# GLU hidden-state low half moved from the vector engine to GpSimd, with GpSimd's norm, zeroing and rotary work interleaved into the GLU steps

A Trainium2 kernel in raw Bass, reviewed for correctness before it was run.

## The reference

~~~python
import numpy as np
import jax
import jax.numpy as jnp
def _softmax(x, axis=-1):
    return jax.nn.softmax(x, axis=axis)
def _gelu(x):
    return jax.nn.gelu(x, approximate=True)
def _silu(x):
    return jax.nn.silu(x)
def _sigmoid(x):
    return jax.nn.sigmoid(x)
def _layernorm(x, axis=-1, eps=1e-05):
    m = jnp.mean(x, axis=axis, keepdims=True)
    v = jnp.var(x, axis=axis, keepdims=True)
    return (x - m) / jnp.sqrt(v + eps)
def _scatter_add(tgt, idx, src, axis=0):
    return tgt.at[idx].add(src)
def _segment_sum(src, seg, n):
    return jax.ops.segment_sum(src, seg, n)
kernel_name = 'mk_macaron_d2_jaxref_r8_ed6a13'
def setup_inputs(seed: int=0):
    np.random.seed(seed)
    _w = jnp.asarray
    def _L0_attn_setup():
        import jax, jax.numpy as jnp
        import numpy as np
        B, S, D = (2, 256, 256)
        H, KVH, DH = (16, 4, 128)
        WIN = 128
        THETA = 10000.0
        def _rotate_half(t):
            half = t.shape[-1] // 2
            return jnp.concatenate([-t[..., half:], t[..., :half]], axis=-1)
        def _rope_tables(seq_len, head_dim, theta, dtype):
            inv_freq = 1.0 / theta ** (jnp.arange(0, head_dim, 2, dtype=jnp.float32) / head_dim)
            freqs = jnp.arange(seq_len, dtype=jnp.float32)[:, None] * inv_freq[None, :]
            cos = jnp.repeat(jnp.cos(freqs), 2, axis=-1).astype(dtype)
            sin = jnp.repeat(jnp.sin(freqs), 2, axis=-1).astype(dtype)
            return (cos[None, :, None, :], sin[None, :, None, :])
        key = jax.random.key(seed)
        ks = jax.random.split(key, 5)
        return {'x': jax.random.normal(ks[0], (B, S, D), dtype=jnp.float32), 'Wq': jax.random.normal(ks[1], (H * DH, D), dtype=jnp.float32) * 0.02, 'Wk': jax.random.normal(ks[2], (KVH * DH, D), dtype=jnp.float32) * 0.02, 'Wv': jax.random.normal(ks[3], (KVH * DH, D), dtype=jnp.float32) * 0.02, 'Wo': jax.random.normal(ks[4], (D, H * DH), dtype=jnp.float32) * 0.02}
    _L0_attn_in = _L0_attn_setup()
    def _L0_ffn_setup():
        import jax, jax.numpy as jnp
        import numpy as np
        HIDDEN = 256
        INTER = 1024
        BATCH, LOCAL_SEQ = (2, 512)
        key = jax.random.key(seed)
        k1, k2, k3 = jax.random.split(key, 3)
        h_shard = jax.random.normal(k1, (BATCH, LOCAL_SEQ, HIDDEN), dtype=jnp.float32)
        w_gate_up = jax.random.normal(k2, (2 * INTER, HIDDEN), dtype=jnp.float32) * 0.02
        w_down = jax.random.normal(k3, (HIDDEN, INTER), dtype=jnp.float32) * 0.02
        return {'h_shard': h_shard, 'w_gate_up': w_gate_up, 'w_down': w_down}
    _L0_ffn_in = _L0_ffn_setup()
    def _L1_attn_setup():
        import jax, jax.numpy as jnp
        import numpy as np
        ROPE_THETA = 10000.0
        def _apply_rope(x, theta=ROPE_THETA):
            L, d_k = (x.shape[-2], x.shape[-1])
            inv_freq = 1.0 / theta ** (jnp.arange(0, d_k, 2, dtype=jnp.float32) / d_k)
            ang = jnp.arange(L, dtype=jnp.float32)[:, None] * inv_freq[None, :]
            ang = jnp.repeat(ang, 2, axis=-1)
            xr = x.reshape(x.shape[:-1] + (d_k // 2, 2))
            rot = jnp.stack((-xr[..., 1], xr[..., 0]), axis=-1).reshape(x.shape)
            return x * jnp.cos(ang) + rot * jnp.sin(ang)
        key = jax.random.key(seed)
        k1, k2, k3 = jax.random.split(key, 3)
        B, L, D = (2, 256, 256)
        std_qkv = np.sqrt(2.0 / (D + 3 * D)).astype(np.float32)
        std_o = np.sqrt(2.0 / (D + D)).astype(np.float32)
        return {'x': jax.random.normal(k1, (B, L, D), dtype=jnp.float32), 'W_qkv': jax.random.normal(k2, (3 * D, D), dtype=jnp.float32) * std_qkv, 'W_o': jax.random.normal(k3, (D, D), dtype=jnp.float32) * std_o}
    _L1_attn_in = _L1_attn_setup()
    def _L1_ffn_setup():
        import jax, jax.numpy as jnp
        import numpy as np
        B, S, H = (2, 128, 256)
        E, K = (8, 2)
        I = 176
        IS = 704
        WSCALE = 0.02
        key = jax.random.key(seed)
        ks = jax.random.split(key, 9)
        f32 = jnp.float32
        return {'hidden_states': jax.random.normal(ks[0], (B, S, H), dtype=f32), 'gate_w': jax.random.normal(ks[1], (E, H), dtype=f32) * WSCALE, 'w_gate': jax.random.normal(ks[2], (E, H, I), dtype=f32) * WSCALE, 'w_up': jax.random.normal(ks[3], (E, H, I), dtype=f32) * WSCALE, 'w_down': jax.random.normal(ks[4], (E, I, H), dtype=f32) * WSCALE, 'sw_gate': jax.random.normal(ks[5], (H, IS), dtype=f32) * WSCALE, 'sw_up': jax.random.normal(ks[6], (H, IS), dtype=f32) * WSCALE, 'sw_down': jax.random.normal(ks[7], (IS, H), dtype=f32) * WSCALE, 'shared_gate_w': jax.random.normal(ks[8], (H, 1), dtype=f32) * WSCALE}
    _L1_ffn_in = _L1_ffn_setup()
    _d = {'L0_attn_x': _L0_attn_in['x'], 'L0_attn_Wq': _L0_attn_in['Wq'], 'L0_attn_Wk': _L0_attn_in['Wk'], 'L0_attn_Wv': _L0_attn_in['Wv'], 'L0_attn_Wo': _L0_attn_in['Wo'], 'L0_ffn_w_gate_up': _L0_ffn_in['w_gate_up'], 'L0_ffn_w_down': _L0_ffn_in['w_down'], 'L1_attn_W_qkv': _L1_attn_in['W_qkv'], 'L1_attn_W_o': _L1_attn_in['W_o'], 'L1_ffn_gate_w': _L1_ffn_in['gate_w'], 'L1_ffn_w_gate': _L1_ffn_in['w_gate'], 'L1_ffn_w_up': _L1_ffn_in['w_up'], 'L1_ffn_w_down': _L1_ffn_in['w_down'], 'L1_ffn_sw_gate': _L1_ffn_in['sw_gate'], 'L1_ffn_sw_up': _L1_ffn_in['sw_up'], 'L1_ffn_sw_down': _L1_ffn_in['sw_down'], 'L1_ffn_shared_gate_w': _L1_ffn_in['shared_gate_w']}
    _x0 = _d['L0_attn_x']
    _d['L0_attn_x'] = jax.random.normal(jax.random.fold_in(jax.random.key(seed), 1), (4, 256, 256), dtype=_x0.dtype)
    del _x0
    return _d
def reference(L0_attn_x, L0_attn_Wq, L0_attn_Wk, L0_attn_Wv, L0_attn_Wo, L0_ffn_w_gate_up, L0_ffn_w_down, L1_attn_W_qkv, L1_attn_W_o, L1_ffn_gate_w, L1_ffn_w_gate, L1_ffn_w_up, L1_ffn_w_down, L1_ffn_sw_gate, L1_ffn_sw_up, L1_ffn_sw_down, L1_ffn_shared_gate_w):
    def _L0_attn_ref(x, Wq, Wk, Wv, Wo):
        import jax, jax.numpy as jnp
        import numpy as np
        B, S, D = (2, 256, 256)
        H, KVH, DH = (16, 4, 128)
        WIN = 128
        THETA = 10000.0
        def _rotate_half(t):
            half = t.shape[-1] // 2
            return jnp.concatenate([-t[..., half:], t[..., :half]], axis=-1)
        def _rope_tables(seq_len, head_dim, theta, dtype):
            inv_freq = 1.0 / theta ** (jnp.arange(0, head_dim, 2, dtype=jnp.float32) / head_dim)
            freqs = jnp.arange(seq_len, dtype=jnp.float32)[:, None] * inv_freq[None, :]
            cos = jnp.repeat(jnp.cos(freqs), 2, axis=-1).astype(dtype)
            sin = jnp.repeat(jnp.sin(freqs), 2, axis=-1).astype(dtype)
            return (cos[None, :, None, :], sin[None, :, None, :])
        b, s, _ = x.shape
        q = (x @ Wq.T).reshape(b, s, H, DH)
        k = (x @ Wk.T).reshape(b, s, KVH, DH)
        v = (x @ Wv.T).reshape(b, s, KVH, DH)
        cos, sin = _rope_tables(s, DH, THETA, x.dtype)
        q = q * cos + _rotate_half(q) * sin
        k = k * cos + _rotate_half(k) * sin
        groups = H // KVH
        k = jnp.repeat(k, groups, axis=2)
        v = jnp.repeat(v, groups, axis=2)
        q = q.transpose(0, 2, 1, 3)
        k = k.transpose(0, 2, 1, 3)
        v = v.transpose(0, 2, 1, 3)
        scale = DH ** (-0.5)
        scores = jnp.einsum('bhqd,bhkd->bhqk', q, k) * scale
        iq = jnp.arange(s)[:, None]
        ik = jnp.arange(s)[None, :]
        mask = iq >= ik - WIN
        scores = jnp.where(mask[None, None, :, :], scores, jnp.float32(-jnp.inf).astype(scores.dtype))
        attn = jax.nn.softmax(scores, axis=-1)
        out = jnp.einsum('bhqk,bhkd->bhqd', attn, v)
        out = out.transpose(0, 2, 1, 3).reshape(b, s, H * DH)
        return out @ Wo.T
    def _L0_ffn_ref(h_shard, w_gate_up, w_down):
        import jax, jax.numpy as jnp
        import numpy as np
        HIDDEN = 256
        INTER = 1024
        BATCH, LOCAL_SEQ = (2, 512)
        batch, local_seq, hidden = h_shard.shape
        gate_up = jnp.einsum('bsh,oh->bso', h_shard, w_gate_up)
        gate, up = jnp.split(gate_up, 2, axis=-1)
        h = jax.nn.silu(gate) * up
        out = jnp.einsum('bsi,hi->bsh', h, w_down)
        return out
    def _L1_attn_ref(x, W_qkv, W_o):
        import jax, jax.numpy as jnp
        import numpy as np
        ROPE_THETA = 10000.0
        def _apply_rope(x, theta=ROPE_THETA):
            L, d_k = (x.shape[-2], x.shape[-1])
            inv_freq = 1.0 / theta ** (jnp.arange(0, d_k, 2, dtype=jnp.float32) / d_k)
            ang = jnp.arange(L, dtype=jnp.float32)[:, None] * inv_freq[None, :]
            ang = jnp.repeat(ang, 2, axis=-1)
            xr = x.reshape(x.shape[:-1] + (d_k // 2, 2))
            rot = jnp.stack((-xr[..., 1], xr[..., 0]), axis=-1).reshape(x.shape)
            return x * jnp.cos(ang) + rot * jnp.sin(ang)
        B, L, D = x.shape
        H = 16
        dh = D // H
        qkv = jnp.einsum('bld,ed->ble', x, W_qkv)
        q, k, v = jnp.split(qkv, 3, axis=-1)
        q = q.reshape(B, L, H, dh).transpose(0, 2, 1, 3)
        k = k.reshape(B, L, H, dh).transpose(0, 2, 1, 3)
        v = v.reshape(B, L, H, dh).transpose(0, 2, 1, 3)
        q = _apply_rope(q)
        k = _apply_rope(k)
        scale = 1.0 / np.sqrt(dh).astype(np.float32)
        att = jnp.einsum('bhqd,bhkd->bhqk', q, k) * scale
        causal = jnp.tril(jnp.ones((L, L), dtype=bool))
        att = jnp.where(causal, att, -jnp.inf)
        p = jax.nn.softmax(att, axis=-1)
        y = jnp.einsum('bhqk,bhkd->bhqd', p, v)
        y = y.transpose(0, 2, 1, 3).reshape(B, L, D)
        return jnp.einsum('bld,ed->ble', y, W_o)
    def _L1_ffn_ref(hidden_states, gate_w, w_gate, w_up, w_down, sw_gate, sw_up, sw_down, shared_gate_w):
        import jax, jax.numpy as jnp
        import numpy as np
        B, S, H = (2, 128, 256)
        E, K = (8, 2)
        I = 176
        IS = 704
        WSCALE = 0.02
        x = hidden_states
        logits = jnp.einsum('bsh,eh->bse', x, gate_w)
        probs = jax.nn.softmax(logits, axis=-1)
        top_w, top_i = jax.lax.top_k(probs, K)
        top_w = top_w / jnp.sum(top_w, axis=-1, keepdims=True)
        onehot = jax.nn.one_hot(top_i, E, dtype=x.dtype)
        combine = jnp.einsum('bsk,bske->bse', top_w, onehot)
        g = jnp.einsum('bsh,ehi->besi', x, w_gate)
        u = jnp.einsum('bsh,ehi->besi', x, w_up)
        h = jax.nn.silu(g) * u
        expert_out = jnp.einsum('besi,eih->besh', h, w_down)
        moe_out = jnp.einsum('besh,bse->bsh', expert_out, combine)
        sh = jax.nn.silu(x @ sw_gate) * (x @ sw_up)
        shared_out = sh @ sw_down
        shared_gate = jax.nn.sigmoid(x @ shared_gate_w)
        return moe_out + shared_out * shared_gate
    x = L0_attn_x
    x = x + 0.5 * _L0_ffn_ref(_layernorm(x, axis=-1), L0_ffn_w_gate_up, L0_ffn_w_down)
    x = x + _L0_attn_ref(_layernorm(x, axis=-1), L0_attn_Wq, L0_attn_Wk, L0_attn_Wv, L0_attn_Wo)
    x = x + 0.5 * _L0_ffn_ref(_layernorm(x, axis=-1), L0_ffn_w_gate_up, L0_ffn_w_down)
    x = x + 0.5 * _L1_ffn_ref(_layernorm(x, axis=-1), L1_ffn_gate_w, L1_ffn_w_gate, L1_ffn_w_up, L1_ffn_w_down, L1_ffn_sw_gate, L1_ffn_sw_up, L1_ffn_sw_down, L1_ffn_shared_gate_w)
    x = x + _L1_attn_ref(_layernorm(x, axis=-1), L1_attn_W_qkv, L1_attn_W_o)
    x = x + 0.5 * _L1_ffn_ref(_layernorm(x, axis=-1), L1_ffn_gate_w, L1_ffn_w_gate, L1_ffn_w_up, L1_ffn_w_down, L1_ffn_sw_gate, L1_ffn_sw_up, L1_ffn_sw_down, L1_ffn_shared_gate_w)
    return x
_drawn_inputs = setup_inputs
def setup_inputs(seed=0):
    import zlib
    import numpy as np
    out = dict(_drawn_inputs(seed))
    spreads = {}
    factors = {'L0_attn_Wq': 8.0,
     'L0_attn_Wk': 8.0,
     'L1_ffn_gate_w': 6.73,
     'L1_ffn_w_gate': 5.908,
     'L1_ffn_w_up': 5.846,
     'L1_ffn_w_down': 5.842,
     'L1_ffn_sw_gate': 4.041,
     'L1_ffn_sw_up': 4.018,
     'L1_ffn_sw_down': 4.016,
     'L1_ffn_shared_gate_w': 8.0}
    for name, (base, spread) in spreads.items():
        noise = np.random.default_rng([zlib.crc32(name.encode()), seed]).standard_normal(out[name].shape)
        drawn = base * np.exp(spread * noise) if base else spread * noise
        out[name] = jnp.asarray(drawn.astype(out[name].dtype))
    for name, factor in factors.items():
        out[name] = (out[name] * factor).astype(out[name].dtype)
    return out
~~~

## The kernel before

This version passed the check below.

Parts that the change does not touch are left out, as marked.

~~~python
import math
from contextlib import ExitStack
import concourse.bass as bass
from concourse import mybir
P = 128
D = 256
KD = D // P
NB = 4
S = 256
TOK = NB * S
TT = TOK // P
HALF = TOK // 2
TPH = HALF // P
UPH = 2
INTER = 1024
JF = INTER // P
E, I_EXP, I_SH = 8, 176, 704
JM = -(-(E * I_EXP + I_SH) // P)
GATES = E + 1
GLU = 3 * D
H0, KV0 = 16, 4
GRP = H0 // KV0
SC0 = P ** -0.5
NS0 = 2 * H0
RU = KV0 + H0
# ... lines 26 to 30 left out
EPS = 1e-5
SX = 2.0 ** 6
SW = 2.0 ** 10
SH = 2.0 ** 5
SQ = 2.0 ** 4
SP = 2.0 ** 10
SR = 2.0 ** 8
A_N, B_N, C_N, D_N = GLU + D, 4 * D, GLU, D
F32, F16, BF16 = mybir.dt.float32, mybir.dt.float16, mybir.dt.bfloat16
ALU = mybir.AluOpType
ACT = mybir.ActivationFunctionType
AX = mybir.AxisListType
PASSES = ((0, 0), (0, 1), (1, 0))
def macaron(nc, x_in, wa_in, wb_in, wc_in, wd_in, wg_in, rope0_in, rope1_in, mask_in, idf_in,
# ... lines 45 to 47 left out
    with ctx:
        def sb(name, shape, dt):
            return ctx.enter_context(nc.sbuf_tensor(name, shape, dt))
        def sem(name):
            return ctx.enter_context(nc.semaphore(name))
        WA = sb("WA", [P, A_N * (JF + 1)], F32)
        WB = sb("WB", [P, B_N * (JF + 1)], F32)
        WC = sb("WC", [P, C_N * (JM + 1)], F32)
        WD = WB[:, 0:D_N * 9]
# ... lines 57 to 60 left out
        WGR = sb("WGR", [P, KD, 16], F32)
        WGS = sb("WGS", [P, 2, KD, 16], F16)
        X = sb("X", [P, TT, D], F32)
        XT = sb("XT", [P, 2, KD, TOK], F16)
        XN = sb("XN", [P, 2, 2, D], F32)
        BST = sb("BST", [P, NB, 2, 6], F32)
        MV = sb("MV", [P, NB, 2, 2], F32)
        RSTD = sb("RSTD", [P, NB, 2, 2], F32)
        NHALF = sb("NHALF", [P, 2], F32)
# ... lines 70 to 73 left out
        KVR = sb("KVR", [P, NK0 + 2 * TT * KV0 * P], F16)
# ... lines 75 to 78 left out
        ARENA = sb("ARENA", [P, 3584], F32)
# ... lines 80 to 83 left out
        HH = ARENA[:, 0:1024].bitcast(F16).rearrange("p (a s n) -> p a s n", a=2, s=2)
# ... lines 85 to 87 left out
        RC = ARENA[:, 2048:2560].rearrange("p (a t e f) -> p a t e f", a=2, t=TPH, e=E)
        RL = ARENA[:, 2560:2624].rearrange("p (t n) -> p t n", t=TPH)
        RE = ARENA[:, 2624:3136].rearrange("p (a t n) -> p a t n", a=8, t=TPH)
        CMB = sb("CMB", [P, TPH, P], F16)
        CBT = sb("CBT", [P, 2, HALF], F16)
        ST = sb("ST", [P, 2, 4, 2], F32)
# ... lines 94 to 99 left out
        MASK = sb("MASK", [P, P], BF16)
        IDH = sb("IDH", [P, P], F16)
        IDB = sb("IDB", [P, P], BF16)
        IDF = sb("IDF", [P, P], F32)
        ZERO = sb("ZERO", [P, P], F16)
        SWT = sb("SWT", [P, 1], F32)
        LNSP = sb("LNSP", [P, 1], F32)
        LNSP2 = sb("LNSP2", [P, 1], F32)
        TRI = sb("TRI", [P, E, E], F32)
        SEL = sb("SEL", [P, JM * P], F16)
        PS = ctx.enter_context(nc.psum_tensor("PS", [P, 8, 512], F32))
        GATE, UP, COMB = (4, 7), 5, 6
        QB, OB = 4, 7
# ... lines 113 to 148 left out
        TILES = [JF, JF, JM, JM]
        STEPS = [0, 2 * JF, 4 * JF, 4 * JF + 2 * JM, 4 * JF + 4 * JM]
        GLU_TURN, GLU_OF = [0, 2, 3, 6], [0, 2, 3, 5]
        Y_SCALE = [0.5 / (SH * SW), 1.0 / (SQ * SW), 0.5 / (SH * SW), 0.5 / (SH * SW), 1.0 / (SQ * SW),
                   0.5 / (SH * SW)]
        TURNS = [(n, h) for n in range(5) for h in range(2)] + [(5, 0), (6, 0), (5, 1), (6, 1)]
        NORMS = [t for t in TURNS if t[0] != 5]
        ROUTED = [(3, 0), (3, 1), (6, 0), (6, 1)]
        def turn_count(n, u):
            return UPH * TURNS.index((n, u // UPH)) + u % UPH
        def norm_count(n, u):
            return UPH * NORMS.index((n, u // UPH)) + u % UPH
        def steps_before(f, hf):
            return STEPS[f] + hf * TILES[f]
        def y_ready(eng, phase, u):
            hf = u // UPH
            if phase in GLU_OF:
                f = GLU_OF.index(phase)
                eng.wait_ge(down_done, steps_before(f, hf) + TILES[f])
            elif phase == 1:
                eng.wait_ge(proj_done, NS0 * hf + NS0 - 1 + u % UPH)
            else:
                eng.wait_ge(proj1_done, u + 1)
# ... lines 172 to 184 left out
        W_ALL = 5 * JF + 1
# ... lines 186 to 190 left out
        def wait_split(eng, count):
            eng.wait_ge(w_lo, count)
            eng.wait_ge(w_lo_pool, count)
        def splits(f, hf, j):
            if (f, hf) == (0, 0):
# ... lines 196 to 205 left out
        HOSTED = {(0, 0): (0, 1), (0, 1): (1, 0), (1, 0): (2, 1), (1, 1): (3, 0), (2, 0): (3, 1),
                  (2, 1): (4, 0), (3, 0): (6, 1), (3, 1): None}
        def run_glu(eng, f, hf, step, side, tile=None):
            if (f, hf) == (2, 1):
                for j in range(3):
# ... lines 211 to 231 left out
        def lagged(i, x, k, n):
            if isinstance(i, int) and not 0 <= 4 * i + x - k < 4 * n:
                return None
            return (i - 1 if x < k else i), (x - k) % 4
        P0, P1 = H0 // 2, H1 // 4
        N_CONST = 3
        ROUTE_STEPS = 14
        def half_of(q, hf):
            return slice(hf * HALF, (hf + 1) * HALF)
        def odd_bank(hf):
            return 2 * (1 - hf)
# ... lines 243 to 246 left out
        def turned_bank(hf):
            return 6 if hf else 0
        def place(hf, i):
            return i % 2 if hf else 1
        def pt1_part(a, s, i):
# ... lines 252 to 257 left out
        def _(sp):
# ... lines 259 to 266 left out
            sp.dma_start(WA[:, 5 * A_N:], wa_in[:, 4 * A_N:]).then_inc(dma_a[4], 16)
            sp.dma_start(WB[:, B_N:], wb_in).then_inc(dma_b[0], 16)
            sp.dma_start(WC[:, C_N:9 * C_N], wc_in[:, 0:8 * C_N]).then_inc(dma_c[0], 16)
            sp.dma_start(WC[:, 9 * C_N:], wc_in[:, 8 * C_N:]).then_inc(dma_c[1], 16)
            sp.wait_ge(proj_done, 2 * NS0)
            sp.dma_start(WD[:, D_N:], wd_in).then_inc(dma_d, 16)
            for u in range(NB):
                sp.wait_ge(x_sum, 5 * NB + u + 1)
                sp.dma_start(o3[:, 2 * u:2 * u + 2, :], X[:, 2 * u:2 * u + 2, :]).then_inc(dma_out, 16)
            sp.wait_ge(dma_out, 16 * NB)
        @block.gpsimd
        def _(pool):
            pl = nc.gpsimd
            pl.memset(ZERO[:, :], 0.0).then_inc(zeroed, 1)
            pl.memset(NHALF[:, :], -0.5).then_inc(zeroed, 1)
            pl.memset(LNSP[:, :], math.log(SP)).then_inc(zeroed, 1)
            pl.memset(SEL[:, :], 0.0).then_inc(zeroed, 1)
            pl.memset(CMB[:, :, :], 0.0).then_inc(zeroed, 1)
            pl.memset(SWT[:, :], SW).then_inc(zeroed, 1)
            pool.wait_ge(zeroed, 6)
            pl.dma_start(SEL[0:32, :], sel_in).then_inc(dma_sel, 16)
            def turn(n, hf):
                for u in range(UPH * hf, UPH * hf + UPH):
                    c = norm_count(n, u)
                    pool.wait_ge(bn_done, 2 * c + 2)
                    pl.tensor_scalar(RSTD[:, u, 0, :], MV[:, u, :, 1], SX ** -2, EPS * SX ** -2,
                                     ALU.mult, ALU.add).then_inc(var_scaled, 1)
                    pool.wait_ge(var_scaled, c + 1)
                    pl.tensor_tensor(RSTD[:, u, 1, :], RSTD[:, u, 0, :], NHALF[:, :],
                                     ALU.pow).then_inc(rstd_done, 1)
            def split(c, raw, hi, lo, back):
                r = share(raw, 1)
                pool.wait_ge(w_hi, c + 1)
                pl.tensor_tensor(r, r, SWT[:, :].broadcast_to(list(r.shape)), ALU.mult).then_inc(w_scaled, 1)
                pool.wait_ge(w_scaled, c + 1)
                pl.tensor_tensor(share(lo, 1), r, share(hi, 1), ALU.subtract).then_inc(w_lo_pool, 1)
            def glu_step(f, hf, j, a):
                for x in splits(f, hf, j):
                    split(*x)
            def glu_side(f, hf, j):
                if j == 0:
                    turn(*HOSTED[f, hf])
            def rope_sine(r, a):
                pool.wait_ge(rope_swap, 2 * r + 2)
                t2 = T2[:, a, :].rearrange("p (b t) -> p b t", b=2)
                pl.tensor_tensor(t2, t2, ROPE0[:, 1:2, :].broadcast_to([P, 2, S]), ALU.mult).then_inc(rope_sin, 1)
            def rope_add(r, a):
                pool.wait_ge(rope_cos, r + 1)
                pool.wait_ge(rope_sin, r + 1)
                pl.tensor_tensor(T1[:, a, :], T1[:, a, :], T2[:, a, :], ALU.add).then_inc(rope_sum, 1)
            def step0(hf, p, x):
                st, r = NS0 * hf + 4 * p + x, RU * hf + KV0 + 2 * p
                more, before = not (isinstance(p, int) and p == P0 - 1), not (isinstance(p, int) and p == 0)
                if x == 0 and before:
                    rope_add(r + 1, 1)
                if x == 2 and more:
                    rope_add(r + 2, 0)
                pool.wait_ge(recip_done, st + 1)
                pr = PR0[:, x % 2, :].rearrange("p (q k) -> p q k", q=2)
                rs = ST[:, x % 2, 3, :].rearrange("p (q k) -> p q k", k=1)
                pl.tensor_tensor(pr, pr, rs.broadcast_to([P, 2, S]), ALU.mult).then_inc(norm_done, 1)
                if x % 2 and more:
                    rope_sine(r + 2 + x // 2, x // 2)
            def attention0(hf, n, th):
                for i in range(KV0 + 2):
                    rope_sine(RU * hf + i, i % 2)
                    rope_add(RU * hf + i, i % 2)
                    if i == (3 if hf else 2):
                        turn(n, th)
                for x in range(4):
                    step0(hf, 0, x)
                with pool.Fori(1, P0 - 1) as p:
                    for x in range(4):
                        step0(hf, p, x)
                for x in range(4):
                    step0(hf, P0 - 1, x)
            def tile1(hf, t, a):
                pool.wait_ge(rope1_mul, 3 * t + 3)
                pl.tensor_tensor(T1[:, a, :], T1[:, a, :], T2[:, a, :], ALU.add).then_inc(rope1_sum, 1)
                t4 = T1[:, a, :].rearrange("p (h o n) -> p h o n", o=1, n=DH1)
                pool.wait_ge(qk1_hi, 2 * t + 2)
                q4 = QK1[:, a, 0:H1, :].rearrange("p h (c s n) -> p h c s n", c=2, s=2)
                k4 = QK1[:, a, H1:, :].rearrange("p h (s c n) -> p h s c n", c=2, s=2)
                pl.tensor_tensor(q4[:, :, :, 1, :], t4[:, 0:H1].broadcast_to([P, H1, 2, DH1]),
                                 q4[:, :, :, 0, :], ALU.subtract).then_inc(qk1_lo, 1)
                pl.tensor_tensor(k4[:, :, 1, :, :], t4[:, H1:].broadcast_to([P, H1, 2, DH1]),
                                 k4[:, :, 0, :, :], ALU.subtract).then_inc(qk1_lo, 1)
            turn(0, 0)
            split(*split_a(0))
            split(*split_a(1))
            run_glu(pool, 0, 0, glu_step, glu_side)
            run_glu(pool, 0, 1, glu_step, glu_side)
            pool.wait_ge(dma_const, 16 * N_CONST)
            attention0(0, 1, 1)
            attention0(1, 2, 0)
            run_glu(pool, 1, 0, glu_step, glu_side)
            run_glu(pool, 1, 1, glu_step, glu_side)
            run_glu(pool, 2, 0, glu_step, lambda f, hf, j: None)
            pool.wait_ge(proj_done, 2 * NS0)
            pool.wait_ge(w_lo_pool, W_ALL)
            k6 = KZ1.rearrange("p (h e) t -> p h e t", e=2)
            pl.memset(k6[P // 2:, :, 0, :], 0.0).then_inc(kz_zero, 1)
            pool.wait_ge(kz_zero, 1)
            pl.memset(k6[0:P // 2, :, 1, :], 0.0).then_inc(kz_zero, 1)
            pool.wait_ge(kz_zero, 2)
            pool.wait_ge(down_done, STEPS[2])
            pl.memset(VB1[:, 0, :, :, DH1:], 1.0).then_inc(ones_set, 1)
            pool.wait_ge(ones_set, 1)
            pl.memset(VB1[:, 1, :, :, DH1:], 0.0).then_inc(ones_set, 1)
            pool.wait_ge(ones_set, 2)
            turn(3, 1)
            turn(4, 0)
            with pool.Fori(0, TPH) as t:
                tile1(0, t, place(0, 0))
            turn(4, 1)
            for i in range(TPH):
                tile1(1, TPH + i, place(1, i))
                if i == 1:
                    turn(6, 0)
            turn(6, 1)
        @block.scalar
        def _(act):
            sc = nc.scalar
            act.dma_start(IDF[:, :], idf_in).then_inc(dma_id, 16)
            act.dma_start(WGR[:, :, :], wg_in).then_inc(dma_wg, 16)
            act.dma_start(T3[:, 0:P], mask_in).then_inc(dma_mask, 16)
            for dst, src in ((ROPE0, rope0_in), (ROPE1, rope1_in), (TRI, tri_in)):
                act.dma_start(dst.ap(), src).then_inc(dma_const, 16)
            def split(c, raw, hi, lo, back):
                after(act, w_lo, c - back + 1)
                after(act, w_lo_pool, c - back + 1)
                sc.activation(hi, raw, ACT.Copy, scale=SW).then_inc(w_hi, 1)
            def turn_high(n, hf):
                for u in range(UPH * hf, UPH * hf + UPH):
                    act.wait_ge(turned, turn_count(n, u) + 1)
                    sc.activation(XT[:, 0, :, u * S:(u + 1) * S],
                                  PS[:, u, :].rearrange("p (k t) -> p k t", k=KD), ACT.Copy).then_inc(turned_hi, 1)
            def routing(n, hf):
                m = ROUTED.index((n, hf))
                act.wait_ge(route, ROUTE_STEPS * m + 2)
                sc.activation(RE[:, 1, :, 0:E], RE[:, 0, :, 0:E], ACT.Exp).then_inc(route_act, 1)
                sc.activation(RE[:, 1, :, E:GATES], RL[:, :, E:GATES], ACT.Tanh, scale=0.5).then_inc(route_act, 1)
            def glu_step(f, hf, j, a):
                st = steps_before(f, hf) + j
                if (f, hf) == (0, 0) and isinstance(j, int) and j < 3:
                    act.wait_ge(dma_a[j + 2], 16)
# ... lines 413 to 419 left out
                else:
                    act.wait_ge(comb_mul, st - STEPS[2] + 1)
                after(act, down_done, st if isinstance(j, int) and j == 0 else st - 1)
                sc.activation(HH[:, a, 0, :], T3[:, :], ACT.Copy).then_inc(hid_hi, 1)
            def glu_side(f, hf, j):
                t = HOSTED[f, hf]
                if t and j == 2:
                    turn_high(*t)
                if t in ROUTED and j == 3:
                    routing(*t)
            def rope_swapped(r, bank, a):
                act.wait_ge(rope_in, r + 1)
                after(act, rope_sum, r - 1)
                lo, hi = slice(0, P // 2), slice(P // 2, P)
                sc.activation(T2[lo, a, :], PS[hi, bank, :], ACT.Copy).then_inc(rope_swap, 1)
                sc.activation(T2[hi, a, :], PS[lo, bank, :], ACT.Copy).then_inc(rope_swap, 1)
# ... lines 436 to 501 left out
            def qk1_high(hf, t, a):
# ... lines 503 to 506 left out
                sc.activation(q4[:, :, :, 0, :], t4[:, 0:H1].broadcast_to([P, H1, 2, DH1]),
                              ACT.Copy).then_inc(qk1_hi, 1)
                sc.activation(k4[:, :, 0, :, :], t4[:, H1:].broadcast_to([P, H1, 2, DH1]),
                              ACT.Copy).then_inc(qk1_hi, 1)
            def copies1(hf, i, t):
                act.wait_ge(qk1_turned, t + 1)
# ... lines 513 to 516 left out
                sc.activation(KZ1.rearrange("p (h e) t -> p h e t", e=2)[P // 2:, :, 1, ds(i * P, P)], k,
                              ACT.Copy).then_inc(q1_copied, 1)
            def tile1(t, e, x):
                if x == 0:
                    values1_high(0, e, t)
# ... lines 522 to 538 left out
            def attention1():
                def half(hf):
                    for q in range(4):
                        step1(hf, 0, q)
                        if q == 2 and hf == 0:
                            turn_high(4, 1)
                    with act.Fori(1, P1) as p:
                        for q in range(4):
                            step1(hf, p, q)
# ... lines 548 to 550 left out
                def high(i):
                    values1_high(1, i, TPH + i)
                    qk1_high(1, TPH + i, place(1, i))
                half(0)
                high(0)
# ... lines 556 to 560 left out
                turn_high(6, 0)
                qk1_high(1, TPH + 3, place(1, 3))
                copies1(1, 2, TPH + 2)
                routing(6, 0)
# ... lines 565 to 568 left out
            act.wait_ge(dma_a[0], 16)
            split(*split_a(0))
            turn_high(0, 0)
            act.wait_ge(dma_wg, 16)
            sc.activation(WGS[:, 0, :, :], WGR[:, :, :], ACT.Copy, scale=SW).then_inc(wg_hi, 1)
            act.wait_ge(dma_a[1], 16)
            split(*split_a(1))
            run_glu(act, 0, 0, glu_step, glu_side)
            act.wait_ge(dma_b[0], 16)
            run_glu(act, 0, 1, glu_step, glu_side)
            act.wait_ge(zeroed, 6)
            attention0(0, 1, 1)
            attention0(1, 2, 0)
            for x in range(3):
                step0(1, P0, x)
            act.wait_ge(dma_c[0], 16)
            run_glu(act, 1, 0, glu_step, glu_side)
            act.wait_ge(dma_c[1], 16)
            act.wait_ge(dma_d, 16)
            run_glu(act, 1, 1, glu_step, glu_side)
            run_glu(act, 2, 0, glu_step, glu_side)
            act.wait_ge(kz_zero, 2)
            run_glu(act, 2, 1, glu_step, glu_side, tile1)
            attention1()
            run_glu(act, 3, 0, glu_step, glu_side)
            run_glu(act, 3, 1, glu_step, glu_side)
        @block.vector
        def _(dve):
            v = nc.vector
            def split(c, raw, hi, lo, back):
                dve.wait_ge(w_hi, c + 1)
                v.scalar_tensor_tensor(share(lo, 0), share(raw, 0), SW, share(hi, 0), ALU.mult,
                                       ALU.subtract).then_inc(w_lo, 1)
            def add_phase(phase, u):
                y_ready(dve, phase, u)
                v.scalar_tensor_tensor(X[:, 2 * u:2 * u + 2, :], y_tiles(u), Y_SCALE[phase],
                                       X[:, 2 * u:2 * u + 2, :], ALU.mult, ALU.add).then_inc(x_sum, 1)
            def turn_add(n, u):
                if n:
                    add_phase(n - 1 if n < 5 else 4, u)
            def turn_variance(n, u):
                c, phase = norm_count(n, u), n - 1 if n < 5 else 4
                if n:
                    dve.wait_ge(x_sum, phase * NB + u + 1)
                else:
                    dve.wait_ge(dma_x[u // UPH], 16)
                for t in range(2):
                    v.bn_stats(BST[:, u, t, :], X[:, 2 * u + t, :]).then_inc(bn_half, 1)
                dve.wait_ge(bn_half, 2 * c + 2)
                for t in range(2):
                    v.bn_aggr(MV[:, u, t, :], BST[:, u, t, :]).then_inc(bn_done, 1)
            def turn_stats(n, hf, units=range(UPH)):
                for u in (UPH * hf + i for i in units):
                    turn_add(n, u)
                    turn_variance(n, u)
            def turn_norm(n, hf):
                for u in range(UPH * hf, UPH * hf + UPH):
                    dve.wait_ge(rstd_done, norm_count(n, u) + 1)
                    for t in range(2):
                        v.tensor_scalar(XN[:, u % 2, t, :], X[:, 2 * u + t, :], MV[:, u, t, 0:1],
                                        RSTD[:, u, 1, t:t + 1], ALU.subtract, ALU.mult).then_inc(xn_done, 1)
            def turn_low(n, hf):
                for u in range(UPH * hf, UPH * hf + UPH):
                    dve.wait_ge(turned_hi, turn_count(n, u) + 1)
                    v.tensor_tensor(XT[:, 1, :, u * S:(u + 1) * S], PS[:, u, :].rearrange("p (k t) -> p k t", k=KD),
                                    XT[:, 0, :, u * S:(u + 1) * S], ALU.subtract).then_inc(turned_lo, 1)
            made = [0]
            def link(ins):
# ... lines 637 to 641 left out
            def routing_ranks(n, hf):
                l, m = RL[:, :, 0:E], RE[:, 2, :, 0:1]
                dve.wait_ge(logits, ROUTED.index((n, hf)) + 1)
                link(v.tensor_scalar(RL[:, :, 0:GATES], PS[:, 2 * hf, 0:TPH * 16].rearrange("p (t n) -> p t n", t=TPH)
                                     [:, :, 0:GATES], 1 / (SX * SW), None, ALU.mult))
                v.tensor_reduce(m, l, AX.X, ALU.max).then_inc(max_route, 1)
                dve.wait_ge(max_route, ROUTED.index((n, hf)) + 1)
                link(v.tensor_tensor(RE[:, 0, :, 0:E], l, per_expert(m), ALU.subtract))
                lf = l.rearrange("p t (o e) -> p t o e", o=1).broadcast_to([P, TPH, E, E])
                le = l.rearrange("p t (e o) -> p t e o", o=1).broadcast_to([P, TPH, E, E])
# ... lines 652 to 657 left out
            def routing_weights(n, hf):
# ... lines 659 to 668 left out
                link(v.tensor_tensor(CMB[:, :, GATES:2 * GATES], RE[:, 7, :, 0:GATES], CMB[:, :, 0:GATES],
                                     ALU.subtract))
                assert made[0] % ROUTE_STEPS == 0, made
            def routing_turned(n, hf):
                dve.wait_ge(cmb_turned, ROUTED.index((n, hf)) + 1)
                v.tensor_copy(CBT[:, hf, :], PS[:, 2 * hf + 1, 0:HALF // 2].bitcast(F16)).then_inc(cbt_done, 1)
            def glu_step(f, hf, j, a):
                st = steps_before(f, hf) + j
                dve.wait_ge(tanh_done, st + 1)
                after(dve, up_mul, st)
                v.scalar_tensor_tensor(T2[:, 0, :], T1[:, 0, :], 1.0, PS[:, GATE[a], :], ALU.add,
                                       ALU.mult).then_inc(gated, 1)
                dve.wait_ge(up_done, st + 1)
                dve.wait_ge(gated, st + 1)
                after(dve, hid_lo, st)
                scale = 0.5 * SH / (SX * SW) ** 2 / (1 if f < 2 else SR)
                v.scalar_tensor_tensor(T3[:, :], T2[:, 0, :], scale, PS[:, up_bank(f, a), :], ALU.mult,
                                       ALU.mult).then_inc(up_mul, 1)
                if f >= 2:
                    dve.wait_ge(comb_done, st - STEPS[2] + 1)
                    dve.wait_ge(up_mul, st + 1)
                    v.tensor_tensor(T3[:, :], T3[:, :], PS[:, COMB, :], ALU.mult).then_inc(comb_mul, 1)
                for x in splits(f, hf, j):
                    split(*x)
                if HOSTED[f, hf] and isinstance(j, int) and j == 1:
                    n, th = HOSTED[f, hf]
                    turn_variance(n, UPH * th + 1)
                dve.wait_ge(hid_hi, st + 1)
                v.tensor_tensor(HH[:, a, 1, :], T3[:, :], HH[:, a, 0, :], ALU.subtract).then_inc(hid_lo, 1)
            def glu_side(f, hf, j):
                t = HOSTED[f, hf]
                if t is None:
                    if j == 1:
                        add_phase(5, 0)
                        add_phase(5, 1)
                    return
                if j == 0:
                    turn_stats(*t, (0,))
                    turn_add(t[0], UPH * t[1] + 1)
                if j in (1, 2):
                    (turn_norm, turn_low)[j - 1](*t)
                if t in ROUTED and j >= 3:
                    (routing_ranks, routing_weights)[j - 3](*t)
            def glu(f, hf, tile=None):
                run_glu(dve, f, hf, glu_step, glu_side, tile)
                if HOSTED[f, hf] in ROUTED:
                    routing_turned(*HOSTED[f, hf])
            def rope_cosine(r, bank, a):
                dve.wait_ge(rope_swap, 2 * r + 2)
                after(dve, rope_lo, r - 1)
# ... lines 719 to 721 left out
            def rope_low(r, a, lo, hi):
                dve.wait_ge(rope_hi, r + 1)
                v.tensor_tensor(lo, T1[:, a, :], hi, ALU.subtract).then_inc(rope_lo, 1)
            def step0(hf, p, x):
                st, r = NS0 * hf + 4 * p + x, RU * hf + KV0 + 2 * p
                more, before = not (isinstance(p, int) and p >= P0 - 1), not (isinstance(p, int) and p in (0, P0))
                if lagged(p, x, 0, P0):
# ... lines 729 to 732 left out
                    dve.wait_ge(max_done, st + 1)
                    v.tensor_scalar(ST[:, x % 2, 1, :], ST[:, x % 2, 0, :], -SC0 / SQ ** 2, None,
                                    ALU.mult).then_inc(shift_done, 1)
                if x == 0 and before:
# ... lines 737 to 743 left out
                if lagged(p, x, 2, P0):
                    dve.wait_ge(pt_hi, st - 1)
                    bank = odd_bank(hf) + 1 if x % 2 else 6
                    v.scalar_tensor_tensor(PT0[:, x % 2, 1, :], PS[:, bank, :], SP, PT0[:, x % 2, 0, :], ALU.mult,
                                           ALU.subtract).then_inc(pt_lo, 1)
                if lagged(p, x, 0, P0):
                    dve.wait_ge(exp_done, 2 * st + 2)
                    v.reciprocal(ST[:, x % 2, 3, :], ST[:, x % 2, 2, :]).then_inc(recip_done, 1)
                if lagged(p, x, 3, P0):
                    dve.wait_ge(ot_hi, st - 2)
                    v.scalar_tensor_tensor(OT0[:, 1 - x % 2, 1, :], PS[:, OB, 0:S], 1 / SP, OT0[:, 1 - x % 2, 0, :],
                                           ALU.mult, ALU.subtract).then_inc(ot_lo, 1)
            def attention0(hf, n, th):
                r = RU * hf
                def value_low(i):
                    t = TPH * hf + i
                    dve.wait_ge(v_hi, t + 1)
                    v.scalar_tensor_tensor(V0[:, 1, t, :], PS[:, value_bank(hf, i), :], SQ / (SX * SW),
                                           V0[:, 0, t, :], ALU.mult, ALU.subtract).then_inc(v_lo, 1)
                for i in range(KV0):
                    rope_cosine(r + i, QB + i % 2, i % 2)
# ... lines 765 to 803 left out
            def values1_low(hf, i, t):
                dve.wait_ge(v1_hi, t + 1)
                v.scalar_tensor_tensor(VB1[:, 1, t, :, 0:DH1],
                                       PS[:, v_bank(hf, i), 0:D].rearrange("p (h n) -> p h n", n=DH1),
                                       SQ / (SX * SW), VB1[:, 0, t, :, 0:DH1], ALU.mult,
                                       ALU.subtract).then_inc(v1_lo, 1)
            def copies1(hf, i, t):
                dve.wait_ge(qk1_turned, t + 1)
                k = PS[0:P // 2, turned_bank(hf) + 1, :].bitcast(F16).rearrange("p (h t) -> p h t", t=P)
                v.tensor_copy(KZ1.rearrange("p (h e) t -> p h e t", e=2)[0:P // 2, :, 0, ds(i * P, P)],
                              k).then_inc(k1_copied, 1)
            def tile1(t, e, x):
                if x == 0:
                    rotate1(0, e, t)
# ... lines 818 to 820 left out
            def step1(hf, p, q):
# ... lines 822 to 833 left out
                if item := lagged(p, q, 3, P1):
# ... lines 835 to 837 left out
                    dve.wait_ge(pv1_done, g - 2)
                    v.reciprocal(r1, o[:, :, DH1:VC1]).then_inc(recip1_done, 1)
                if lagged(p, q, 2, P1):
                    for i in range(2):
                        dve.wait_ge(pt1_hi, 2 * g - 3 + i)
                        v.tensor_tensor(pt1_part(a, 1, i), PS[:, 6 + i, 0:BLK1 * P], pt1_part(a, 0, i),
                                        ALU.subtract).then_inc(pt1_lo, 1)
                if item:
                    dve.wait_ge(recip1_done, g - 2)
                    v.tensor_tensor(O1S[:, TPH * hf:TPH * hf + 4, ds((4 * item[0] + item[1]) * DH1, DH1)],
                                    o[:, :, 0:DH1], r1.broadcast_to([P, 4, DH1]), ALU.mult).then_inc(o1_done, 1)
            def attention1():
                def half(hf):
# ... lines 851 to 887 left out
            turn_stats(0, 0)
            turn_norm(0, 0)
            split(*split_a(0))
            dve.wait_ge(dma_mask, 16)
            v.tensor_copy(MASK[:, :], T3[:, 0:P]).then_inc(narrowed, 1)
            turn_low(0, 0)
            dve.wait_ge(narrowed, 3)
            dve.wait_ge(wg_hi, 1)
            v.scalar_tensor_tensor(WGS[:, 1, :, :], WGR[:, :, :], SW, WGS[:, 0, :, :], ALU.mult,
                                   ALU.subtract).then_inc(wg_lo, 1)
            split(*split_a(1))
            glu(0, 0)
            glu(0, 1)
            dve.wait_ge(dma_const, 16 * N_CONST)
            attention0(0, 1, 1)
            attention0(1, 2, 0)
            for x in range(3):
                step0(1, P0, x)
            glu(1, 0)
            glu(1, 1)
            glu(2, 0)
            dve.wait_ge(kz_zero, 2)
            glu(2, 1, tile1)
            attention1()
            glu(3, 0)
            glu(3, 1)
            for u in range(UPH, NB):
                add_phase(5, u)
        @block.tensor
        def _(pe):
            te = nc.tensor
            def product(dst, left, right, first=True, last=True):
                for n, (a, b) in enumerate(PASSES):
                    ins = te.matmul(dst, left(a), right(b), start=first and n == 0, stop=last and n == 2,
                                    skip_group_check=True)
                return ins
            def turn(n, hf):
                for u in range(UPH * hf, UPH * hf + UPH):
                    if n == 5:
                        pe.wait_ge(o1_done, NG1 * (hf + 1))
                    else:
                        pe.wait_ge(xn_done, 2 * norm_count(n, u) + 2)
                    for t in range(2):
                        for k in range(KD):
# ... lines 932 to 934 left out
            def clear(hf):
                for u in range(UPH * hf, UPH * hf + UPH):
                    te.matmul(PS[:, u, :], ZERO[:, :], SEL[:, 0:512], start=True, stop=False, skip_group_check=True)
            def route_logits(n, hf):
                pe.wait_ge(turned_lo, turn_count(n, UPH * hf + 1) + 1)
                if (n, hf) == (3, 0):
                    pe.wait_ge(wg_lo, 1)
                for t in range(TPH):
                    tok = slice((TPH * hf + t) * P, (TPH * hf + t + 1) * P)
                    for k in range(KD):
                        ins = product(PS[:, 2 * hf, t * 16:(t + 1) * 16], lambda s: XT[:, s, k, tok],
# ... lines 946 to 953 left out
            def down(f, hf, j, a, st):
                pe.wait_ge(hid_lo, st + 1)
                w = weights(f)
                for t in range(TPH):
                    ins = product(y_tiles(UPH * hf + t // 2)[:, t % 2, :], lambda s: HH[:, a, s, t * P:(t + 1) * P],
                                  lambda s: w[:, j, s, 2 * D:3 * D], first=False, last=False)
                ins.then_inc(down_done, 1)
            def last_down(f, hf):
                j = TILES[f] - 1
                down(f, hf, j, j % 2, steps_before(f, hf) + j)
            def glu(f, hf, tail):
                w, n = weights(f), GLU_TURN[f]
                tok = slice(hf * HALF, (hf + 1) * HALF)
                def step(f, hf, j, a):
                    st = steps_before(f, hf) + j
                    start = isinstance(j, int) and j == 0
                    if start:
                        pe.wait_ge(turned_lo, turn_count(n, UPH * hf + 1) + 1)
                    if (f, hf) == (0, 0):
                        wait_split(pe, j + 1)
                    if (f, hf) == (2, 0) and isinstance(j, int) and j in (0, 4):
                        wait_split(pe, W_ALL if j else W_ALL - 1)
                    after(pe, gated, st if start else st - 1)
                    for k in range(KD):
# ... lines 978 to 1013 left out
            def step0(hf, p, x):
# ... lines 1015 to 1048 left out
                if item := lagged(p, x, 4, P0):
                    pp, xx = item
                    pe.wait_ge(ot_lo, st - 3)
                    for t in range(2):
                        ins = product(y_tiles(UPH * hf + xx % 2)[:, t, :], lambda s: OT0[:, xx % 2, s, t * P:(t + 1) * P],
                                      lambda s: WB16[:, 2 * pp + xx // 2, s, D:2 * D], False, False)
                    ins.then_inc(proj_done, 1)
                if x % 2 == 0 and not (isinstance(p, int) and p >= P0 - 1):
                    queries(hf, 2 * p + 2 + x // 2, QB, r + 2 + x // 2, r + 2 + x // 2)
            def attention0(hf, n, th):
                r = RU * hf
                tok = slice(hf * HALF, (hf + 1) * HALF)
                def values(i):
# ... lines 1062 to 1066 left out
                    ins.then_inc(v_in, 1)
                pe.wait_ge(turned_lo, turn_count(1, UPH * hf + 1) + 1)
                for i in range(KV0):
                    after(pe, rope_cos, r + i - 1)
# ... lines 1071 to 1088 left out
                clear(hf)
                pe.wait_ge(turned_lo, turn_count(n, UPH * th + 1) + 1)
                for x in range(4):
                    step0(hf, 0, x)
# ... lines 1093 to 1108 left out
            def turn_qk(hf, t, a):
# ... lines 1110 to 1115 left out
                ins.then_inc(qk1_turned, 1)
            def tile1(t, e, x):
                if x == 0:
                    pe.wait_ge(turned_lo, turn_count(4, 1) + 1)
# ... lines 1120 to 1175 left out
            def attention1():
# ... lines 1177 to 1203 left out
                last_down(2, 1)
                pe.wait_ge(ones_set, 2)
                half(0)
                queries_keys1(1, 0, TPH)
# ... lines 1208 to 1303 left out
def kernel(**inputs):
# ... lines 1305 to 1311 left out
    for name, a in zip(names, [t["L0_attn_x"]] + _pack(np, t) + _tables(np)):
        a = np.ascontiguousarray(a)
        arrays[name + "_dram"] = a
        args.append(nc.dram_tensor(name + "_dram", a.shape, mybir.dt.from_np(a.dtype), kind="ExternalInput").ap())
    args.append(nc.dram_tensor("out_dram", (NB, S, D), F32, kind="ExternalOutput").ap())
# ... lines 1317 to 1319 left out
~~~

## The change

The low fp16 half of the GLU hidden state, `HH[:, a, 1, :]`, is now computed on GpSimd, which frees the vector engine in every GLU step. GpSimd therefore walks all eight GLU halves in step with the other engines. Its other work is placed between those steps: the rstd turns go one unit per step, the `KZ1` and `VB1` preparation becomes four pieces inside (2, 0), and the layer-1 rotary adds become a `tile1` hook in (2, 1). The waits on `kz_zero` rise from 2 to 4 to match the four memsets.

~~~diff
--- before.py
+++ after.py
@@ -284,10 +284,10 @@
             pl.memset(CMB[:, :, :], 0.0).then_inc(zeroed, 1)
             pl.memset(SWT[:, :], SW).then_inc(zeroed, 1)
             pool.wait_ge(zeroed, 6)
             pl.dma_start(SEL[0:32, :], sel_in).then_inc(dma_sel, 16)
-            def turn(n, hf):
-                for u in range(UPH * hf, UPH * hf + UPH):
+            def turn(n, hf, units=range(UPH)):
+                for u in (UPH * hf + i for i in units):
                     c = norm_count(n, u)
                     pool.wait_ge(bn_done, 2 * c + 2)
                     pl.tensor_scalar(RSTD[:, u, 0, :], MV[:, u, :, 1], SX ** -2, EPS * SX ** -2,
                                      ALU.mult, ALU.add).then_inc(var_scaled, 1)
@@ -300,13 +300,34 @@
                 pl.tensor_tensor(r, r, SWT[:, :].broadcast_to(list(r.shape)), ALU.mult).then_inc(w_scaled, 1)
                 pool.wait_ge(w_scaled, c + 1)
                 pl.tensor_tensor(share(lo, 1), r, share(hi, 1), ALU.subtract).then_inc(w_lo_pool, 1)
             def glu_step(f, hf, j, a):
+                st = steps_before(f, hf) + j
+                pool.wait_ge(hid_hi, st + 1)
+                pl.tensor_tensor(HH[:, a, 1, :], T3[:, :], HH[:, a, 0, :], ALU.subtract).then_inc(hid_lo, 1)
                 for x in splits(f, hf, j):
                     split(*x)
             def glu_side(f, hf, j):
-                if j == 0:
-                    turn(*HOSTED[f, hf])
+                if HOSTED[f, hf] and j < 2:
+                    turn(*HOSTED[f, hf], (j,))
+                if (f, hf) == (2, 0) and j > 0:
+                    prepare1(j - 1)
+            def prepare1(i):
+                pool.wait_ge(proj_done, 2 * NS0)
+                pool.wait_ge(hid_lo, STEPS[2] + i + 2)
+                pool.wait_ge(w_lo_pool, W_ALL)
+                pool.wait_ge(rstd_done, norm_count(3, NB - 1) + 1)
+                k6 = KZ1.rearrange("p (h e) t -> p h e t", e=2)
+                rows = slice(P // 2, P) if i % 2 == 0 else slice(0, P // 2)
+                heads = slice(i // 2 * H1 // 4, (i // 2 + 1) * H1 // 4)
+                pl.memset(k6[rows, heads, i % 2, :], 0.0).then_inc(kz_zero, 1)
+                pool.wait_ge(kz_zero, i + 1)
+                if i == 3:
+                    pool.wait_ge(down_done, STEPS[2])
+                    pl.memset(VB1[:, 0, :, :, DH1:], 1.0).then_inc(ones_set, 1)
+                    pool.wait_ge(ones_set, 1)
+                    pl.memset(VB1[:, 1, :, :, DH1:], 0.0).then_inc(ones_set, 1)
+                    pool.wait_ge(ones_set, 2)
             def rope_sine(r, a):
                 pool.wait_ge(rope_swap, 2 * r + 2)
                 t2 = T2[:, a, :].rearrange("p (b t) -> p b t", b=2)
                 pl.tensor_tensor(t2, t2, ROPE0[:, 1:2, :].broadcast_to([P, 2, S]), ALU.mult).then_inc(rope_sin, 1)
@@ -339,19 +360,25 @@
                     for x in range(4):
                         step0(hf, p, x)
                 for x in range(4):
                     step0(hf, P0 - 1, x)
-            def tile1(hf, t, a):
+            def rotated1(t, a):
                 pool.wait_ge(rope1_mul, 3 * t + 3)
                 pl.tensor_tensor(T1[:, a, :], T1[:, a, :], T2[:, a, :], ALU.add).then_inc(rope1_sum, 1)
+            def qk1_low(t, a):
+                pool.wait_ge(qk1_hi, 2 * t + 2)
                 t4 = T1[:, a, :].rearrange("p (h o n) -> p h o n", o=1, n=DH1)
-                pool.wait_ge(qk1_hi, 2 * t + 2)
                 q4 = QK1[:, a, 0:H1, :].rearrange("p h (c s n) -> p h c s n", c=2, s=2)
                 k4 = QK1[:, a, H1:, :].rearrange("p h (s c n) -> p h s c n", c=2, s=2)
                 pl.tensor_tensor(q4[:, :, :, 1, :], t4[:, 0:H1].broadcast_to([P, H1, 2, DH1]),
                                  q4[:, :, :, 0, :], ALU.subtract).then_inc(qk1_lo, 1)
                 pl.tensor_tensor(k4[:, :, 1, :, :], t4[:, H1:].broadcast_to([P, H1, 2, DH1]),
                                  k4[:, :, 0, :, :], ALU.subtract).then_inc(qk1_lo, 1)
+            def tile1(t, e, x):
+                if x == 0:
+                    rotated1(t, place(0, e))
+                if x == 1:
+                    qk1_low(t, place(0, e))
             turn(0, 0)
             split(*split_a(0))
             split(*split_a(1))
             run_glu(pool, 0, 0, glu_step, glu_side)
@@ -360,31 +387,18 @@
             attention0(0, 1, 1)
             attention0(1, 2, 0)
             run_glu(pool, 1, 0, glu_step, glu_side)
             run_glu(pool, 1, 1, glu_step, glu_side)
-            run_glu(pool, 2, 0, glu_step, lambda f, hf, j: None)
-            pool.wait_ge(proj_done, 2 * NS0)
-            pool.wait_ge(w_lo_pool, W_ALL)
-            k6 = KZ1.rearrange("p (h e) t -> p h e t", e=2)
-            pl.memset(k6[P // 2:, :, 0, :], 0.0).then_inc(kz_zero, 1)
-            pool.wait_ge(kz_zero, 1)
-            pl.memset(k6[0:P // 2, :, 1, :], 0.0).then_inc(kz_zero, 1)
-            pool.wait_ge(kz_zero, 2)
-            pool.wait_ge(down_done, STEPS[2])
-            pl.memset(VB1[:, 0, :, :, DH1:], 1.0).then_inc(ones_set, 1)
-            pool.wait_ge(ones_set, 1)
-            pl.memset(VB1[:, 1, :, :, DH1:], 0.0).then_inc(ones_set, 1)
-            pool.wait_ge(ones_set, 2)
-            turn(3, 1)
-            turn(4, 0)
-            with pool.Fori(0, TPH) as t:
-                tile1(0, t, place(0, 0))
+            run_glu(pool, 2, 0, glu_step, glu_side)
+            run_glu(pool, 2, 1, glu_step, glu_side, tile1)
             turn(4, 1)
             for i in range(TPH):
-                tile1(1, TPH + i, place(1, i))
+                rotated1(TPH + i, place(1, i))
+                qk1_low(TPH + i, place(1, i))
                 if i == 1:
                     turn(6, 0)
-            turn(6, 1)
+            run_glu(pool, 3, 0, glu_step, glu_side)
+            run_glu(pool, 3, 1, glu_step, glu_side)
         @block.scalar
         def _(act):
             sc = nc.scalar
             act.dma_start(IDF[:, :], idf_in).then_inc(dma_id, 16)
@@ -586,9 +600,9 @@
             act.wait_ge(dma_c[1], 16)
             act.wait_ge(dma_d, 16)
             run_glu(act, 1, 1, glu_step, glu_side)
             run_glu(act, 2, 0, glu_step, glu_side)
-            act.wait_ge(kz_zero, 2)
+            act.wait_ge(kz_zero, 4)
             run_glu(act, 2, 1, glu_step, glu_side, tile1)
             attention1()
             run_glu(act, 3, 0, glu_step, glu_side)
             run_glu(act, 3, 1, glu_step, glu_side)
@@ -692,10 +706,8 @@
                     split(*x)
                 if HOSTED[f, hf] and isinstance(j, int) and j == 1:
                     n, th = HOSTED[f, hf]
                     turn_variance(n, UPH * th + 1)
-                dve.wait_ge(hid_hi, st + 1)
-                v.tensor_tensor(HH[:, a, 1, :], T3[:, :], HH[:, a, 0, :], ALU.subtract).then_inc(hid_lo, 1)
             def glu_side(f, hf, j):
                 t = HOSTED[f, hf]
                 if t is None:
                     if j == 1:
@@ -905,9 +917,9 @@
                 step0(1, P0, x)
             glu(1, 0)
             glu(1, 1)
             glu(2, 0)
-            dve.wait_ge(kz_zero, 2)
+            dve.wait_ge(kz_zero, 4)
             glu(2, 1, tile1)
             attention1()
             glu(3, 0)
             glu(3, 1)
~~~

## The check

The check is the build for the chip, then a run in the instruction-level simulator with its race detector on. The run must end, and the outputs must be finite and agree with the reference within bounds. The ways it can end:

A. it passes
B. a data race: two accesses to the same memory (SBUF, PSUM or DRAM) that nothing orders, a PSUM bank conflict among them
C. a semaphore race: a wait that different increments can meet, or an increment or clear that is not ordered with a wait and can change what the wait sees
D. deadlock or hang: instructions wait on each other for ever, whether the build finds the cycle, the simulator stops, or the run times out
E. NaN or inf turns up in an output or on the way
F. wrong values: finite, but they differ from the reference by more than the check allows
G. a read of memory that was never written or still holds another tile's data, or an access out of bounds
H. the build refuses the kernel: no space, an operand or instruction that the hardware rules do not allow, or a check of the builder such as low-precision accumulation
I. the chip stops the program with an error

## The review, before the run

**T3 and HH.**
- DVE writes `T3` (`up_mul`, then `comb_mul` for f >= 2). ACT waits for that and writes `HH[:, a, 0, :]`, incrementing `hid_hi`. Pool waits `hid_hi >= st + 1`, so it sees both writes through ACT.
- DVE's next write of `T3` is behind `after(dve, hid_lo, st)`, which now means Pool's read is complete, and transitively ACT's.
- ACT rewrites `HH[:, a, 0]` two steps later behind `down_done >= st - 1`. PE's `down` waited on `hid_lo`, so Pool's read is over. The same chain orders Pool's own rewrite of `HH[:, a, 1]`.
- At j = 0 the wait is `down_done >= st`, so the odd tile count of 17 does no harm.

**What `hid_lo` used to imply.** It no longer covers DVE's splits and `turn_variance` of the same step. Neither touches PSUM. The visible weight waits use `wait_split`, which names both `w_lo` and `w_lo_pool`. Earlier DVE work is still implied through `up_mul`/`comb_mul`.

**DVE without its `hid_hi` wait.** Its side work has its own waits: `y_ready`, `rstd_done`, `turned_hi`, `logits`. Its next `gated` waits `tanh_done`, which ACT issues after the earlier `hid_hi`.

**Turns.** A whole turn at j = 0 would deadlock. Unit 1's `bn_done` comes from DVE step 1, whose `up_mul` waits for step 0's `hid_lo`, and later steps need Pool too. Splitting by `(j,)` puts unit 1 after Pool's step 1. DVE runs `turn_variance` for unit 1 inside step 1 and `turn_norm` in side 1, so the order closes. Pool's turn order still matches `NORMS`: (3,1), (4,0), (4,1), (6,0), (6,1).

**Splits.** Pool now splits after `hid_hi(st)`, while ACT most likely issues its high halves before it.
- One split per step is safe, because ACT waits only for the previous step's Pool split.
- Two consecutive rows of one array in a single step would deadlock.
- `W_ALL = 41 = 8 + 8 + 17 + 8` and the `back` argument point to C and D rows alternating in (1, 1) with `back` 2, which reaches only the previous step.

**prepare1.**
- DVE indexes `(routing_ranks, routing_weights)[j - 3]` for (2, 0), so sides run for j = 0..4 and i = 0..3.
- `hid_lo >= STEPS[2] + i + 2` is Pool's own step just issued. `norm_count(3, 3) + 1 = 16` was reached by the turn called just before. `proj_done >= 64` precedes the D splits. `down_done >= 32` is already implied by `hid_hi` at j = 4.
- Heads are 0:4 and 4:8, rows 64:128 with e = 0 and 0:64 with e = 1. Together they cover the old two memsets. `kz_zero` reaches 4, and both visible waits are 4.
- The old memsets had no wait on (2, 0)'s downs.

**Least trusted place.** `pool.wait_ge(w_lo_pool, W_ALL)` already applies at j = 1. If split 40 sat in step 2 or 3 of (2, 0), Pool would wait on itself. PE's waits (`W_ALL - 1` at j = 0, `W_ALL` at j = 4) leave exactly one split there. Row 16 of C follows naturally as step 0's split, so the wait should be met.

**tile1.** `rotated1` waits `rope1_mul`, and `qk1_low` waits `qk1_hi` one step later. ACT's high halves need `rope1_sum`, given one hook earlier. Even if ACT ran one hook later, its step needs only a `hid_lo` that Pool has already given. T1/T2 slot 1 (`place(0, e)` is 1) is apart from the GLU's slot 0.

**Hardware rules.** `T3` and `HH` are SBUF, so the Trainium skill's PSUM page, which bars GpSimd from PSUM, is respected. F32 minus F16 into F16 is already used in Pool's `split`. The arithmetic is unchanged, and no unwritten memory is newly read.

**Semaphores.** `hid_lo` has one visible producer, and successive increments are chained through DVE, ACT and `hid_hi`.

Chances: A 75%, B 6%, C 2%, D 12%, E 0.5%, F 2%, G 0.5%, H 1.5%, I 0.5%.

Forecast: A

## The result

The version passed the check.

## Which parts matter

Each of these was run through the same check:

- the change without its part at lines 696 to 909 (from `dve.wait_ge(hid_hi, st + 1)`) of the kernel before: failed with a data race ("RaceCondition: Single-core race (core 0) / WRITE(ARENA) without proper synchronization with prior op WRITE(ARENA) which is DVE instruction #24, but this WRITE is only synchronized with DVE instructions through #22. / Prior Instruction I-2444 : DVE TensorTensor wait:S[hid_hi]>=1 out=[dt.float16@ARENA_set+512:[[7168, 128], [1, 512]]] in=[dt.float32@T3_set:[[512, 128], [1, 512]], dt.float16@ARENA_set:[[7168, 128], [1, 512]]] op=AluOpType.subtract  update:S[hid_lo]++1")

## Why

Two things have to hold: every low half of the hidden state has exactly one writer, and GpSimd, now on the critical path of each GLU step, never waits for something that needs its own later work.

**One writer of `HH[:, a, 1, :]`.** The Pool step waits `pool.wait_ge(hid_hi, st + 1)`. ACT's `hid_hi` copy follows DVE's `up_mul` or `comb_mul`, so that wait covers both `T3` and the high half. PE's `down` waits `hid_lo >= st + 1` before it reads both halves. ACT's `after(act, down_done, ...)` keeps the slot until PE is done with it.

The slip here is to add the Pool subtract and leave DVE's in place. That was run, together with the old `kz_zero` wait on DVE, and failed with a data race. The prior write is DVE's subtract with wait `S[hid_hi]>=1`, output at `ARENA_set+512`. `HH` holds two slots of two 512-element fp16 halves at the start of `ARENA`, so 512 is slot 0, low half. The second writer is not named in the message. Pool's subtract fits: its `hid_hi` wait covers DVE work before ACT's copy, not DVE's own later subtract. `hid_lo` would also rise twice a step, so PE's wait could be met early (not run alone).

**`T3` used again.** DVE rewrites `T3` behind `after(dve, hid_lo, st)`. That line did not change, but it now waits for Pool's read. Because the increment moved with the operation, the old waits kept their meaning for `HH` and `T3`.

**Pool waiting for itself.** `prepare1(j - 1)` in side j waits `hid_lo >= STEPS[2] + j + 1`, which only Pool's step j supplies. The pass therefore means that Pool's step j comes before its side j. An offset one higher would name step j + 1, later in Pool's own stream, and Pool would stop (not run). `pool.wait_ge(w_lo_pool, W_ALL)` moved from after the whole of (2, 0) to its side 1. Only Pool's split is seen to increment that semaphore, so the pass means all 41 splits are issued by then. `norm_count(3, NB - 1) + 1` is 16 and is supplied by the turn called just before in side 1.

**Norm turns.** Unit 0 is taken in side 0 and unit 1 in side 1. DVE makes unit 1's `bn_done` inside step 1, ahead of its `turn_norm` in side 1. The units still come in `NORMS` order, so `bn_done`, `var_scaled` and `rstd_done` keep their counts.

**`KZ1` in four pieces.** With 16 heads, `heads` is 0:4 for i = 0, 1 and 4:8 for i = 2, 3. Rows alternate with `i % 2`. The pieces together equal the two old memsets, and `kz_zero` ends at 4, which ACT and DVE now await. Waits left at 2 were not run alone; the failed run stopped on `HH`, so it says nothing of this count.

**Numerics.** The subtract has the same operands and fp16 output, and the outputs agreed with the reference.

**Not settled.** One part only was left out in a run. Whether the unit-by-unit turns, each wait in `prepare1` or the two-stage `tile1` hook are needed was not run. `run_glu`, `splits`, `after` and the definition of `KZ1` lie wholly or partly in lines left out, so what `KZ1` overlays cannot be checked here.

## On a chip

The pass says nothing about speed. The Trainium skill's GPSIMD Engine Reference puts a two-input elementwise operation at about twice VectorE's time, on an SBUF interface shared with VectorE instructions that have two SBUF inputs. Whether freeing VectorE repays that on a chip is shown by nothing here.

## The review in hindsight

The forecast was right. The deciding step was the `T3` and `HH` chain: Pool's `hid_hi` wait, then `hid_lo` to PE and to DVE's next `T3` write. The run with DVE's subtract kept confirms that this part has to change with the Pool side.

One claim is too strong: "A whole turn at j = 0 would deadlock." By the review's own reading Pool issues step 0's subtract before side 0. In code order, the waiter would be Pool's turn in side 0, and the holder DVE's `turn_variance` in step 1. Of Pool's hidden-state steps, DVE's `up_mul` there needs step 0's `hid_lo`, already given. DVE's splits of step 1 also come before `turn_variance`; they wait for `w_hi`, and ACT's split waits for earlier Pool splits, but nothing printed shows these to be Pool's step 1 split. The visible code shows a wait but no cycle, and this form was not run. Later steps do need Pool, through `after(dve, hid_lo, st)`, but unit 1's `turn_variance` is in step 1, not in them.

The doubt over `w_lo_pool` reaching `W_ALL` by side 1 was well placed, and the pass settles it.

## What to carry to other kernels

When an operation moves to another engine, remove it from the old engine in the same change and let its semaphore increment move with it; here the version with both writers left in raced on the shared buffer. Then read every old wait on that semaphore again, since it now stands for the new engine's progress. When work is folded into an in-order engine's loop, check that each wait whose only producer is that same engine is met by an instruction earlier in its own stream.
